# A change to a kernel

A Trainium2 kernel in raw Bass. Each change is traced through the code before it is run; then its result is given, and at the end why.

## The inputs

The reference program's inputs, by name, type and shape:

~~~text
x: float32 [4, 512, 64, 64]
L0_conv_norm_g: float32 [512]
L0_conv_norm_b: float32 [512]
L0_conv_in_proj_w: float32 [512, 128]
L0_conv_conv_w: float32 [256, 4]
L0_conv_conv_b: float32 [256]
L0_conv_x_proj_w: float32 [40, 256]
L0_conv_dt_proj_w: float32 [256, 8]
L0_conv_dt_proj_b: float32 [256]
L0_conv_A_log: float32 [256, 16]
L0_conv_D_param: float32 [256]
L0_conv_out_proj_w: float32 [128, 256]
L0_conv_proj_w: float32 [512, 512]
L0_conv_proj_b: float32 [512]
L0_conv_skip_scale: float32 [1]
L1_attn_Wq: float32 [512, 512]
L1_attn_bq: float32 [512]
L1_attn_Wk: float32 [512, 512]
L1_attn_bk: float32 [512]
L1_attn_Wv: float32 [512, 512]
L1_attn_bv: float32 [512]
L1_attn_Wo: float32 [512, 512]
L1_attn_bo: float32 [512]
L1_attn_temperature: float32 [1]
L1_ffn_weight: float32 [512, 512]
L1_ffn_bias: float32 [512]
~~~

## The kernel

This version passes the check below. Parts that the changes do not touch are left out, as marked.

~~~python
from contextlib import ExitStack
import numpy as np
import concourse.bass as bass
from concourse import mybir
F32 = mybir.dt.float32
BF16 = mybir.dt.bfloat16
ALU = mybir.AluOpType
ACT = mybir.ActivationFunctionType
P = 128
T = 512
KT = 4
NS = 16
NM = 2
# ... lines 14 to 16 left out
HR = 4
# ... lines 18 to 20 left out
def need(eng, sem, value):
    if isinstance(value, int) and value <= 0:
        return
    eng.wait_ge(sem, value)
def setup_stage(nc, io, k):
# ... lines 26 to 29 left out
    with ExitStack() as ctx:
        def sb(name, shape, dt=F32):
            return ctx.enter_context(nc.sbuf_tensor(name, shape, dt))
# ... lines 33 to 62 left out
        def _(sp):
            cols = lambda a: a.rearrange("(k p) -> p k", p=P)
            xp, n = io["x_proj_w"], 0
            NR = xp.shape[0] - 2 * NS
            loads = [
# ... lines 68 to 73 left out
                (k["b"][:, :], cols(io["norm_b"])), (k["pb"][:, :], cols(io["proj_b"])),
                (k["A"][:, :, :], io["A_log"].rearrange("(m p) s -> p m s", p=P)),
                (k["skip"][:, :], io["skip_scale"].rearrange("(a n) -> a n", a=1).broadcast_to([P, 1])),
# ... lines 77 to 80 left out
            for at in (0, 64, 96):
                sp.dma_start(raw_xp[at:at + 2 * NS, :], xp[NR:NR + 2 * NS, :]).then_inc(w_ld, 16)
# ... lines 83 to 93 left out
        def _(pool):
# ... lines 95 to 97 left out
            nc.gpsimd.memset(k["sel"][:, :, :], 0.0).then_inc(small, 1)
# ... lines 99 to 119 left out
            for n, (at, s0, one) in enumerate([(at, s0, one) for at in (0, 64, 96) for s0, one in ((0, 0.5), (NS, 1.0))]):
                pool.wait_ge(small, 5 + n)
                part = k["sel"][:, s0:s0 + NS, :]
                nc.gpsimd.affine_select(out=part, in_=part, compare_op=ALU.not_equal, fill=one, base=-at - s0,
                                        pattern=[[-1, NS], [0, P]], channel_multiplier=1).then_inc(small, 1)
# ... lines 125 to 136 left out
        def _(act):
            for n, (_, dst) in enumerate(turns):
                act.wait_ge(tr_ready, n + 1)
                scale = 0.5 if KT <= n < KT + NM else 1.0
                nc.scalar.activation(dst, tr[n % 2][:, :], ACT.Copy, scale=scale).then_inc(tr_copied, 1)
            act.wait_ge(w_ld, 16 * 17)
            act.wait_ge(consts, 8)
            nc.scalar.activation(k["A"][:, :, :], k["A"][:, :, :], ACT.Exp).then_inc(gn_act, 1)
            act.wait_ge(gn_act, 1)
            nc.scalar.activation(k["A"][:, :, :], k["A"][:, :, :], ACT.Copy, scale=-1.0).then_inc(gn_act, 1)
            nc.scalar.activation(k["cbh"][:, :], k["cb"][:, :], ACT.Copy, scale=0.5).then_inc(gn_act, 1)
            nc.scalar.activation(k["D"][:, :], k["D"][:, :], ACT.Copy, scale=0.5).then_inc(gn_act, 1)
# ... lines 149 to 151 left out
            nc.scalar.activation(k["gsc"][:, :], gv[:, :], ACT.Exp, scale=-0.5).then_inc(gn_act, 1)
        @block.vector
        def _(dve):
            dve.wait_ge(w_ld, 16 * 17)
            dve.wait_ge(consts, 8)
            for m in range(NM):
                for t in range(TAPS):
                    nc.vector.tensor_scalar(k["cdiag"][:, m, t, :], k["ident"][:, :], cw[:, m, t:t + 1],
                                            None, ALU.mult)
# ... lines 161 to 172 left out
            nc.vector.tensor_tensor(gv[:, :], ms[:, 0, :], ms[:, 0, :], ALU.mult).then_inc(ms_ready, 1)
# ... lines 174 to 178 left out
            nc.vector.tensor_tensor(gv[:, :], gm[:, 0, :], gm[:, 0, :], ALU.mult).then_inc(gn_step, 1)
# ... lines 180 to 182 left out
            nc.vector.scalar_tensor_tensor(out=k["gbi"][:, :], in0=gm[:, 0, :], scalar=-1.0,
                                           in1=k["gsc"][:, :], op0=ALU.mult, op1=ALU.mult)
def mamba_stage(nc, io, k, x1):
    x = io["x"]
    NBATCH, C, L = x.shape
    NT = L // T
    PAIRS = NBATCH // 2
    BODIES = NT * PAIRS
    CH = 2 * KT
    with ExitStack() as ctx:
        def sb(name, shape, dt=F32):
            return ctx.enter_context(nc.sbuf_tensor(name, shape, dt))
        def pb(name):
            return ctx.enter_context(nc.psum_tensor(name, [P, T], F32))
        def sem(name):
            return ctx.enter_context(nc.semaphore(name))
        xb = [sb(f"xb{j}", [P, KT, T]) for j in range(2)]
        xn = [sb(f"xn{j}", [P, KT, T]) for j in range(2)]
        sq = sb("sq", [P, KT, T])
        rs = sb("rs", [P, T])
# ... lines 203 to 209 stand in the diff
        rest = sb("rest", [P, T])
        parts = [sb(f"parts{j}", [P, T], BF16) for j in range(2)]
        ex = sb("ex", [P, NM, T])
        lnp = sb("lnp", [P, NM, T])
        lost = sb("lost", [P, T])
        rel = sb("rel", [P, NM, T])
        dt = [sb(f"dt{j}", [P, NM, T]) for j in range(2)]
        u = [sb(f"u{j}", [P, NM, T]) for j in range(2)]
        dbx = [sb(f"dbx{j}", [P, NM, T]) for j in range(2)]
# ... lines 219 to 228 stand in the diff
        P_ready, P_free, Q_ready, Q_free = sem("P_ready"), sem("P_free"), sem("Q_ready"), sem("Q_free")
        xg_ready, sq1_ready, rs1_ready, nm1_ready, xn_ready = (
            sem(s) for s in ("xg_ready", "sq1_ready", "rs1_ready", "nm1_ready", "xn_ready"))
        sq2_ready, rs2_ready, nm2_ready, yn_ready = (
            sem(s) for s in ("sq2_ready", "rs2_ready", "nm2_ready", "yn_ready"))
        ln_step = sem("ln_step")
        halo_in, halo_saved = sem("halo_in"), sem("halo_saved")
        xc_ready, zs_ready = sem("xc_ready"), sem("zs_ready")
        part_copied, rest_ready, parts_ready = sem("part_copied"), sem("rest_ready"), sem("parts_ready")
        abs_ready, ex_ready, ln_ready, lost_step, dt_ready, u_ready = (
            sem(s) for s in ("abs_ready", "ex_ready", "ln_ready", "lost_step", "dt_ready", "u_ready"))
        B_ready, C_ready, dbx_ready, cs_ready, dA_ready = (
            sem(s) for s in ("B_ready", "C_ready", "dbx_ready", "cs_ready", "dA_ready"))
        scan_done, st_saved, hc_ready, hc_used = (
            sem(s) for s in ("scan_done", "st_saved", "hc_ready", "hc_used"))
        y_used, yg_ready = sem("y_used"), sem("yg_ready")
        def prep_no(g, I, c, n):
            final = isinstance(I, int) and I == 2 * BODIES - 1
            return PREP * g + LN * (I + 1 + (c == KT - 1 and not final)) + n
        def ln1_no(I, n):
            return n if isinstance(I, int) and I == 0 else (PREP * KT + LN) * I - PREP + n
# ... lines 250 to 258 left out
        def bodies(eng, body):
            body(0, True, False)
            with eng.Fori(1, BODIES - 1) as i:
                body(i, False, False)
            body(BODIES - 1, False, True)
        def steps(i, first, last):
            for ch in range(CH):
                for s in range(NS):
                    yield (ch, s, CH * i + ch, 2 * i + ch // KT,
                           not (first and ch == 0), not (last and ch == CH - 1))
        @block.sync
        def _(sp):
# ... lines 271 to 280 left out
            with sp.Fori(0, BODIES - 1) as i:
# ... lines 282 to 284 left out
            for j in range(2):
                store(BODIES - 1, j)
        @block.tensor
        def _(pe):
            mm = nc.tensor.matmul
            def group(ready, free, n, bank, pairs):
                need(pe, free, n)
                last = len(pairs) - 1
                for a, (w, v) in enumerate(pairs):
                    ins = mm(bank[:, :], w, v, start=(a == 0), stop=(a == last))
# ... lines 295 to 297 left out
            def ln1(I, j, n):
                need(pe, *((xg_ready, KT * (I + 1)) if n == 0 else (sq1_ready, I + 1)))
                mean_of(P_ready, P_free, ln1_no(I, n), bP, xn[j] if n == 0 else sq)
            def prep(g, I, ch, n):
                c, j, q = ch % KT, ch // KT % 2, ch % 2
                no = prep_no(g, I, c, n)
                if n < 2:
                    if n == 0:
                        need(pe, xn_ready, KT * (I + 1))
                    group(P_ready, P_free, no, bP, [(k["w_in"][:, n * P:(n + 1) * P], xn[j][:, c, :])])
                elif n < 4:
                    m = n - 2
                    need(pe, P_free, prep_no(g, I, c, m) + 1)
                    need(pe, halo_in, g + 1)
                    group(P_ready, P_free, no, bP,
                          [(k["cdiag"][:, m, t, :], xi[:, m, t:t + T]) for t in range(TAPS)])
                elif n == 4:
                    need(pe, xc_ready, NM * (g + 1))
                    group(P_ready, P_free, no, bP, [(k["w_xp"][:, m, :], xc[q][:, m, :]) for m in range(NM)])
                else:
                    need(pe, P_free, prep_no(g, I, c, 4) + 1)
                    group(P_ready, P_free, no, bP, [(k["w_dt"][:, n - 5, :], dbc[:, :])])
            def gate(g, I, ch, m):
# ... lines 321 to 330 stand in the diff
                need(pe, hc_ready, NS * g + s + 1)
                for m in range(NM):
                    ins = mm(yp[m][:, :], k["ident"][:, :], hc[s % 2][:, m, :], start=(s == 0), stop=(s == NS - 1))
                ins.then_inc(hc_used, 1)
            def out(g, I):
                need(pe, yg_ready, g + 1)
# ... lines 337 to 350 left out
            def tail(s, g, I, c):
                if s == 1:
                    out(g, I)
                if c == KT - 1 and s in POST_PE:
                    post(I, POST_PE.index(s))
            def body(i, first, last):
                for ch, s, g, I, before, after in steps(i, first, last):
                    if s < NS - 2:
                        spread(NS * g + s + 2, s + 2, ch % 2)
                    elif after:
                        if s == NS - 2:
                            pe.wait_ge(parts_ready, g + 2)
                        spread(NS * g + s + 2, s + 2 - NS, (ch + 1) % 2)
                    if s >= 2:
                        total(g, s - 2)
                    if before:
                        tail(s, g - 1, 2 * i + (ch - 1) // KT, (ch - 1) % KT)
                    if after and s in PREP_PE:
                        prep(g + 1, 2 * i + (ch + 1) // KT, ch + 1, PREP_PE.index(s))
# ... lines 370 to 373 left out
                    if s == NS - 1:
                        total(g, NS - 2)
                        total(g, NS - 1)
            for n in range(LN):
                ln1(0, 0, n)
            for n in range(PREP):
                prep(0, 0, 0, n)
# ... lines 381 to 384 left out
            for s in range(NS):
                tail(s, CH * BODIES - 1, 2 * BODIES - 1, KT - 1)
        @block.scalar
        def _(act):
            A = nc.scalar.activation
            def ln1_scale(i, j, I, c):
                if c == 0:
                    act.wait_ge(x_ld[j], 16 * (i + 1))
                    if not (isinstance(I, int) and I < 2):
                        need(act, Q_free, out_no(KT * (I - 1) - 1, I - 2) + 1)
                at = bass.ds(i % PAIRS * (2 * KT) + j * KT + c, 1)
                A(xn[j][:, c, :], xb[j][:, c, :], ACT.Identity, scale=k["gsc"][:, at],
                  bias=k["gbi"][:, at]).then_inc(xg_ready, 1)
            def ln1_square(I, j):
                act.wait_ge(P_free, ln1_no(I, 0) + 1)
                if not (isinstance(I, int) and I < 2):
                    need(act, Q_ready, post_no(I - 2, 1) + 1)
                A(sq[:, :, :], xn[j][:, :, :], ACT.Square).then_inc(sq1_ready, 1)
            def rstd(ready, free, n, bank, done):
                act.wait_ge(ready, n + 1)
                A(rs[:, :], bank[:, :], ACT.Ln, bias=k["eps"][:, :]).then_inc(free, 1)
                act.wait_ge(free, n + 1)
                A(rs[:, :], rs[:, :], ACT.Exp, scale=-0.5).then_inc(done, 1)
            def affine(v, src, n, c, done):
                act.wait_ge(src, n)
                A(v[:, c, :], v[:, c, :], ACT.Identity, scale=k["g"][:, c:c + 1],
                  bias=k["b"][:, c:c + 1]).then_inc(done, 1)
            def prep(g, I, ch, n):
                no = prep_no(g, I, ch % KT, n)
                q = ch % 2
                act.wait_ge(P_ready, no + 1)
                if n < 2:
                    if n == 0:
                        need(act, halo_saved, g)
                    A(xi[:, n, HALO:], bP[:, :], ACT.Copy).then_inc(P_free, 1)
# ... lines 420 to 441 stand in the diff
            def softplus(g):
                act.wait_ge(ex_ready, NM * (g + 1))
                need(act, dt_ready, g)
                A(lnp[:, :, :], ex[:, :, :], ACT.Ln, bias=1.0).then_inc(ln_ready, 1)
# ... lines 446 to 457 stand in the diff
                        act.wait_ge(Q_free, post_no(I, 0) + 1)
                        need(act, P_ready, ln1_no(I, 1) + 1)
                        A(sq[:, :, :], y2[:, :, :], ACT.Square).then_inc(sq2_ready, 1)
                    if s == 5:
                        rstd(Q_ready, Q_free, post_no(I, 1), bQ, rs2_ready)
                    if s in (8, 9):
                        for a in range(2):
                            affine(y2, nm2_ready, I + 1, 2 * (s - 8) + a, yn_ready)
            def body(i, first, last):
                for ch, s, g, I, before, after in steps(i, first, last):
                    n = NS * g + s
                    decay(n, s, ch % 2, 0, g)
                    decay(n, s, ch % 2, 1, g)
                    if s < NS - 1 or after:
                        c_copy(n + 1, (s + 1) % HR)
                    if before:
# ... lines 474 to 479 stand in the diff
                        gate(g, I, Z_ACT.index(s))
                    more = not (last and ch >= KT)
                    j = (ch // KT + 1) % 2
                    if ch % KT == 1 and more:
                        if s in (5, 6, 7, 9):
                            ln1_scale(i + (ch // KT), j, I + 1, (5, 6, 7, 9).index(s))
                        if s == 13:
                            ln1_square(I + 1, j)
                        if s == 14:
                            rstd(P_ready, P_free, ln1_no(I + 1, 1), bP, rs1_ready)
                    if ch % KT == 2 and s in (2, 5, 6, 9) and more:
                        affine(xn[j], nm1_ready, I + 2, (2, 5, 6, 9).index(s), xn_ready)
            for c in range(KT):
                ln1_scale(0, 0, 0, c)
            ln1_square(0, 0)
            rstd(P_ready, P_free, ln1_no(0, 1), bP, rs1_ready)
            for c in range(KT):
# ... lines 497 to 502 stand in the diff
            for s in range(NS):
                tail(s, CH * BODIES - 1, 2 * BODIES - 1, KT - 1)
        @block.vector
        def _(dve):
            tt = nc.vector.tensor_tensor
            stt = nc.vector.scalar_tensor_tensor
            def centre(ready, free, n, bank, v):
                dve.wait_ge(ready, n + 1)
                tt(v[:, :, :], v[:, :, :], bank[:, :].unsqueeze(1).broadcast_to([P, KT, T]), ALU.subtract)\
                    .then_inc(free, 1)
            def prep(g, I, ch, n):
                no = prep_no(g, I, ch % KT, n)
                q = ch % 2
                if n in (2, 3):
                    m = n - 2
                    dve.wait_ge(P_free, no + 1)
                    stt(out=xc[q][:, m, :], in0=th[:, m, :], scalar=1.0, in1=xc[q][:, m, :],
                        op0=ALU.add, op1=ALU.mult).then_inc(xc_ready, 1)
                elif n >= 5:
                    m = n - 5
                    step = 2 * (NM * g + m)
                    dve.wait_ge(ex_ready, NM * g + m + 1)
                    nc.vector.tensor_scalar(lost[:, :], ex[:, m, :], 1.0, -1.0, ALU.add, ALU.add)\
                        .then_inc(lost_step, 1)
                    dve.wait_ge(lost_step, step + 1)
                    tt(lost[:, :], ex[:, m, :], lost[:, :], ALU.subtract).then_inc(lost_step, 1)
                    need(dve, dt_ready, g)
                    dve.wait_ge(lost_step, step + 2)
                    stt(out=rel[:, m, :], in0=bP[:, :], scalar=k["dtb"][:, m:m + 1], in1=lost[:, :],
                        op0=ALU.add, op1=ALU.max).then_inc(P_free, 1)
            def gate(g, I, m):
# ... lines 534 to 541 stand in the diff
            def split_last(g, q):
                dve.wait_ge(part_copied, 2 * g + 2)
                tt(parts[q][96:P, :], rest[96:P, :], parts[q][96:P, :], ALU.subtract).then_inc(parts_ready, 1)
            def drive(n, s, q, g):
                if s == 0:
# ... lines 547 to 553 stand in the diff
                need(dve, st_saved, n - HR + 1)
# ... lines 555 to 568 stand in the diff
                    dve.wait_ge(y_used, NM * (g + 1))
                    dve.wait_ge(zs_ready, NM * (g + 1))
                    if not (isinstance(g, int) and g == 0):
                        need(dve, Q_ready, out_no(g - 1, I if c else I - 1) + 1)
                    stt(out=yg[:, :, :], in0=yt[:, :, :], scalar=0.5, in1=zs[:, :, :],
                        op0=ALU.mult, op1=ALU.mult).then_inc(yg_ready, 1)
                if s == 2:
                    dve.wait_ge(Q_ready, out_no(g, I) + 1)
                    stt(out=y2[:, c, :], in0=xn[j][:, c, :], scalar=k["skip"][:, :], in1=bQ[:, :],
                        op0=ALU.mult, op1=ALU.add).then_inc(Q_free, 1)
                if c == KT - 1:
                    if s == 3:
                        dve.wait_ge(Q_free, post_no(I, 0))
                        centre(Q_ready, Q_free, post_no(I, 0), bQ, y2)
                    if s in (10, 11, 12, 13):
                        o = s - 10
                        no = post_no(I, LN + o)
                        dve.wait_ge(Q_ready, no + 1)
                        stt(out=xb[j][:, o, :], in0=bQ[:, :], scalar=k["pb"][:, o:o + 1], in1=xb[j][:, o, :],
                            op0=ALU.add, op1=ALU.add).then_inc(Q_free, 1)
            def body(i, first, last):
                for ch, s, g, I, before, after in steps(i, first, last):
                    n = NS * g + s
                    if s < NS - 1:
                        drive(n + 1, s + 1, ch % 2, g)
                    elif after:
                        drive(n + 1, 0, (ch + 1) % 2, g + 1)
                    scans(n, s, i % PAIRS * CH + ch)
                    if before:
                        tail(s, g - 1, 2 * i + (ch - 1) // KT, (ch - 1) % CH)
# ... lines 599 to 606 stand in the diff
                    if ch % KT == 1 and s == 12 and not (last and ch >= KT):
                        centre(P_ready, P_free, ln1_no(I + 1, 0), bP, xn[(ch // KT + 1) % 2])
# ... lines 609 to 620 stand in the diff
            def scaled(v, rsem, I, done):
                pool.wait_ge(rsem, I + 1)
                tt(v[:, :, :], v[:, :, :], rs[:, :].unsqueeze(1).broadcast_to([P, KT, T]), ALU.mult)\
                    .then_inc(done, 1)
            def halo(at):
                return k["halo"][:, bass.ds(at, 1), :, :].rearrange("p a m t -> p (a m) t")
            def prep_waits(s, g, I, c):
                if s == 1:
                    if not (isinstance(g, int) and g == 0):
                        pool.wait_ge(P_ready, prep_no(g - 1, I if c else I - 1, (c - 1) % KT, 3) + 1)
                        pool.wait_ge(halo_saved, g)
# ... lines 632 to 652 stand in the diff
                need(pool, dA_ready, NM * NS * (g - 1))
                tt(dt[q][:, :, :], lnp[:, :, :], rel[:, :, :], ALU.add).then_inc(dt_ready, 1)
                pool.wait_ge(dt_ready, g + 1)
                need(pool, dbx_ready, NS * (g - 1))
                tt(u[q][:, :, :], dt[q][:, :, :], xc[q][:, :, :], ALU.mult).then_inc(u_ready, 1)
            def weigh(n, s, at):
                pool.wait_ge(cs_ready, n + 1)
                need(pool, hc_used, n - 1)
                pool.wait_ge(scan_done, NM * (n + 1))
                tt(hc[s % 2][:, :, :], h[s % HR][:, :, :], cs[s % HR][:, :].unsqueeze(1).broadcast_to([P, NM, T]),
                   ALU.mult).then_inc(hc_ready, 1)
                kept = k["state"][:, bass.ds(at, 1), :].rearrange("p a (m s) -> p (a m) s", m=NM)
                nc.gpsimd.tensor_copy(kept[:, :, s:s + 1], h[s % HR][:, :, T - 1:T]).then_inc(st_saved, 1)
            def body(i, first, last):
                for ch, s, g, I, before, after in steps(i, first, last):
                    at = i % PAIRS * CH + ch
                    nxt = at + 1 if ch < CH - 1 else (i + 1) % PAIRS * CH
                    I1 = 2 * i + (ch + 1) // KT
                    if after:
# ... lines 672 to 678 stand in the diff
                        step_size(g + 1, I1, (ch + 1) % KT, (ch + 1) % 2)
# ... lines 680 to 688 stand in the diff
NU_COLS = 128
HEADS = 8
PAIR = 16
QKV = 12
OF = 8
ROUND = 1.5 * 2 ** 23
# ... lines 695 to 721 left out
def attention_stage(nc, io, x1, out):
# ... lines 723 to 725 left out
    with ExitStack() as ctx:
        def sb(name, shape, dt=F32):
            return ctx.enter_context(nc.sbuf_tensor(name, shape, dt))
        def pb(name):
            return ctx.enter_context(nc.psum_tensor(name, [P, T], F32))
# ... lines 731 to 758 left out
        bl = pb("a_bl")
        pr = [pb("a_pr0"), pb("a_pr1")]
        bc, bg = pb("a_bc"), pb("a_bg")
        wb = [pb("a_wb0"), pb("a_wb1")]
# ... lines 763 to 776 left out
        def lnA_no(U, n):
            return n if isinstance(U, int) and U == 0 else 4 * U - LN + n
        def lnB_no(i, n):
            return 4 * i + (LN if isinstance(i, int) and i == NU - 1 else 2 * LN) + n
        def qkv_no(U, a):
            return a // 2 + (0 if isinstance(U, int) and U == 0 else 10 * U - OF // 2)
        def of_no(i, a):
            return 10 * i + (QKV // 2 if isinstance(i, int) and i == NU - 1 else QKV) + a // 2
# ... lines 785 to 792 left out
        def _(sp):
# ... lines 794 to 802 left out
            loads = [
# ... lines 804 to 813 left out
                (rtemp[:, :], io["attn_temperature"].rearrange("(a n) -> a n", a=1).broadcast_to([P, 1])),
# ... lines 815 to 819 left out
            def body(i, j, more):
                if more and not (isinstance(i, int) and i == NU - 2):
# ... lines 822 to 831 left out
        def _(pe):
            mm = nc.tensor.matmul
            def accumulate(bank, pairs):
                last = len(pairs) - 1
                for a, (wt, mv) in enumerate(pairs):
                    ins = mm(bank, wt, mv, start=(a == 0), stop=(a == last))
# ... lines 838 to 878 left out
            def feature_sums(U):
# ... lines 880 to 883 left out
                for at, src in ((0, q), (32, kx)):
                    for n in range(NB):
                        for c in range(KT):
                            row = at + n * HEADS + 2 * c
                            pairs.append((put[:, P - row:2 * P - row], src[:, c, n * W:(n + 1) * W]))
                accumulate(bg[:, W:2 * W], pairs)
            def dots(U, c):
                pe.wait_ge(prd_ready, KT * U + c + 1)
                for a in range(PAIR):
                    row = a * HEADS + 2 * c
                    ins = mm(bg[:, 0:W], put[:, P - row:2 * P - row], prd[c % 2][:, a, :],
# ... lines 895 to 917 left out
            def spread_w(i, c):
                if c == 0:
                    pe.wait_ge(w_ready, i + 1)
                for n in range(NB):
                    no = PAIR * i + NB * c + n
                    need(pe, wb_free, no - 1 if c or n else no)
                    for s in range(NB):
                        ins = mm(wb[n % 2][:, s * W:(s + 1) * W], spread[:, c, n * NB + s, :], w[:, :],
# ... lines 926 to 964 left out
            mm(bc[:, 0:2], M["mean"], fsum[:, :], start=True, stop=True).then_inc(fw_pe, 1)
# ... lines 966 to 975 left out
        def _(act):
            A = nc.scalar.activation
            def squareA(U):
                act.wait_ge(l_free, lnA_no(U, 0) + 1)
                if not (isinstance(U, int) and U == 0):
                    act.wait_ge(l_ready, lnA_no(U, 0))
                A(sq[:, :, :], qn[:, :, :], ACT.Square).then_inc(sqa, 1)
            def rstd(no, done, used, count):
                act.wait_ge(l_ready, no + 1)
                need(act, used, count)
                A(rs[:, :], bl[:, :], ACT.Ln, bias=eps[:, :]).then_inc(l_free, 1)
                act.wait_ge(l_free, no + 1)
                A(rs[:, :], rs[:, :], ACT.Exp, scale=-0.5).then_inc(done, 1)
            def qkv(U, a):
                b, o = a % 2, a % KT
                act.wait_ge(pr_ready[b], qkv_no(U, a) + 1)
                if a < 2 * KT:
                    if o == 0:
                        need(act, g_free, U)
                    A((q if a < KT else kx)[:, o, :], pr[b][:, :], ACT.Tanh, scale=0.5,
                      bias=(bqh if a < KT else bkh)[:, o:o + 1]).then_inc(pr_free[b], 1)
                else:
                    need(act, wb_free, PAIR * (U - 1) + NB * (o + 1))
                    A(v[:, o, :], pr[b][:, :], ACT.Identity, bias=bias["bv"][:, o:o + 1]).then_inc(pr_free[b], 1)
            def take_dots(U):
                act.wait_ge(prd_used, KT * (U + 1))
                need(act, w_ready, U)
                A(gs[:, :, :].rearrange("p a t -> p (a t)"), bg[:, 0:2 * W], ACT.Copy).then_inc(g_free, 1)
            def body(i, j, more):
# ... lines 1005 to 1009 left out
                A(al[:, :], csk[:, :], ACT.Tanh, scale=0.5).then_inc(al_ready, 1)
# ... lines 1011 to 1013 left out
                A(e[:, :], mx[:, :], ACT.Exp).then_inc(e_ready, 1)
# ... lines 1015 to 1018 left out
                A(sq[:, :, :], xf[:, :, :], ACT.Square).then_inc(sqb, 1)
# ... lines 1020 to 1022 left out
                for o in range(KT):
# ... lines 1024 to 1026 left out
                    A(y[:, o, :], pr[b][:, :], ACT.Identity, bias=bias["bf"][:, o:o + 1]).then_inc(pr_free[b], 1)
            act.wait_ge(w_ld, 16 * 15)
            A(bqh[:, :], bias["bq"][:, :], ACT.Copy, scale=0.5).then_inc(fw_act, 1)
            A(bkh[:, :], bias["bk"][:, :], ACT.Copy, scale=0.5).then_inc(fw_act, 1)
            act.wait_ge(fw, 5)
            A(y[:, :, :], wf[:, :, :], ACT.Sign, bias=fneg[:, :]).then_inc(fw_act, 1)
# ... lines 1033 to 1040 left out
        def _(dve):
            tt, ts, stt = nc.vector.tensor_tensor, nc.vector.tensor_scalar, nc.vector.scalar_tensor_tensor
            def centre(no, dst, src):
                dve.wait_ge(l_ready, no + 1)
                tt(dst[:, :, :], src[:, :, :], bl[:, :].unsqueeze(1).broadcast_to([P, KT, T]), ALU.subtract)\
                    .then_inc(l_free, 1)
            def centreA(U, j):
                if not (isinstance(U, int) and U == 0):
# ... lines 1049 to 1052 left out
            def sigmoid(U, a0, dst, done):
                for b in range(2):
                    dve.wait_ge(pr_free[b], qkv_no(U, a0 + 2 + b) + 1)
                ts(dst[:, :, :], dst[:, :, :], 0.5, 0.5, ALU.mult, ALU.add).then_inc(done, 1)
            def products(U, c):
# ... lines 1058 to 1060 left out
                for n in range(NB):
                    ins = tt(prd[c % 2][:, n * NB:(n + 1) * NB, :],
                             q[:, c, n * W:(n + 1) * W].unsqueeze(1).broadcast_to([P, NB, W]),
                             kx[:, c, :].rearrange("p (s t) -> p s t", s=NB), ALU.mult)
                ins.then_inc(prd_ready, 1)
            def chain(i, n):
                dve.wait_ge(c_ready, KT * i + n + 1)
                step = 7 * i
                if n == 0:
# ... lines 1070 to 1074 left out
                    tt(tk[:, :, :].rearrange("p a t -> p (a t)"), rec[:, :, :].rearrange("p a t -> p (a t)"),
                       bc[:, 2 * W:4 * W], ALU.mult).then_inc(c_free, 1)
                elif n == 1:
# ... lines 1078 to 1081 left out
                    ts(z[:, :], z[:, :], 1.0, rtemp[:, 0:1], ALU.min, ALU.mult).then_inc(csk_ready, 1)
                elif n == 2:
                    need(dve, e_ready, i)
                    dve.wait_ge(csk_ready, 2 * i + 2)
                    tt(mx[:, :], z[:, :], bc[:, 0:W], ALU.max).then_inc(c_step, 1)
                    dve.wait_ge(c_step, step + 3)
                    tt(mx[:, :], mx[:, :], bc[:, W:2 * W], ALU.max).then_inc(c_step, 1)
                    dve.wait_ge(c_step, step + 4)
                    tt(mx[:, :], mx[:, :], bc[:, 2 * W:3 * W], ALU.max).then_inc(c_free, 1)
                    dve.wait_ge(c_free, KT * i + 3)
                    tt(mx[:, :], z[:, :], mx[:, :], ALU.subtract).then_inc(zz_ready, 1)
                    dve.wait_ge(al_ready, i + 1)
                    stt(out=w1[:, :], in0=al[:, :], scalar=1.0, in1=rec[:, 1, :], op0=ALU.add, op1=ALU.mult)\
                        .then_inc(c_step, 1)
                else:
                    dve.wait_ge(e_ready, i + 1)
                    stt(out=w2[:, :], in0=gs[:, 0, :], scalar=0.5 * C, in1=e[:, :], op0=ALU.mult, op1=ALU.mult)\
# ... lines 1099 to 1101 left out
                    tt(w2[:, :], w1[:, :], w2[:, :], ALU.mult).then_inc(c_step, 1)
                    dve.wait_ge(c_step, step + 7)
                    dve.wait_ge(c_free, KT * i + 4)
                    if not (isinstance(i, int) and i == 0):
                        dve.wait_ge(wb_ready, PAIR * i)
                    tt(w[:, :], w2[:, :], rsum[:, :], ALU.mult).then_inc(w_ready, 1)
            def weigh(i, c):
                for n in range(NB):
# ... lines 1110 to 1115 left out
                    tt(prod[n % 2][:, :, :].rearrange("p s t -> p (s t)"), wb[n % 2][:, :], v[:, c, :], ALU.mult)\
# ... lines 1117 to 1125 left out
            def quantise(i):
# ... lines 1127 to 1131 left out
                ts(qd[:, :, :], qd[:, :, :], 7.0, ROUND, ALU.mult, ALU.add).then_inc(y_step, 1)
                dve.wait_ge(y_step, 2 * i + 2)
                ts(qd[:, :, :], qd[:, :, :], ROUND, 1.0 / 7.0, ALU.subtract, ALU.mult).then_inc(qd_ready, 1)
            def body(i, j, more):
# ... lines 1136 to 1151 left out
                if not (isinstance(i, int) and i == 0):
# ... lines 1153 to 1166 left out
            ts(fmean[:, :], bc[:, 0:2], 1.0 / C, None, ALU.mult).then_inc(fw, 1)
            dve.wait_ge(fw, 4)
            ts(fneg[:, :], fmean[:, 0:1], -1.0, None, ALU.mult).then_inc(fw, 1)
            nc.vector.reciprocal(rtemp[:, :], rtemp[:, :]).then_inc(fw, 1)
            dve.wait_ge(fw_act, 3)
            tt(y[:, :, :], y[:, :, :], wf[:, :, :], ALU.subtract).then_inc(fw, 1)
            dve.wait_ge(fw, 7)
            tt(y[:, :, :], wf[:, :, :], y[:, :, :], ALU.add).then_inc(fw, 1)
            dve.wait_ge(fw, 8)
            ts(wf[:, :, :], y[:, :, :], fmean[:, 1:2], None, ALU.mult).then_inc(fw, 1)
# ... lines 1177 to 1184 left out
        def _(pool):
            tt = nc.gpsimd.tensor_tensor
            def scaled(v_, rsem, n, done):
                pool.wait_ge(rsem, n)
                tt(v_[:, :, :], v_[:, :, :], rs[:, :].unsqueeze(1).broadcast_to([P, KT, T]), ALU.mult)\
                    .then_inc(done, 1)
            def prepareA(U, j):
                scaled(qn, rsa, U + 1, qn_ready)
                pool.wait_ge(qn_ready, U + 1)
                tt(X[j][:, :, :], X[j][:, :, :], qn[:, :, :], ALU.add).then_inc(r1_ready, 1)
            def add_up(i, c):
                for n in range(NB):
# ... lines 1197 to 1200 left out
                    tt(half[:, :, :], pr_[:, 0:2, :], pr_[:, 2:4, :], ALU.add).then_inc(half_ready, 1)
                    pool.wait_ge(half_ready, no + 1)
                    tt(up[:, c, n, :], half[:, 0, :], half[:, 1, :], ALU.add).then_inc(up_ready, 1)
            def finish(i):
                pool.wait_ge(qd_ready, i + 1)
                for o in range(KT):
                    tt(qd[:, o, :], qd[:, o, :], y[:, o, :], ALU.subtract).then_inc(ste_step, 1)
                pool.wait_ge(ste_step, 2 * KT * i + KT)
                for o in range(KT):
                    tt(qd[:, o, :], y[:, o, :], qd[:, o, :], ALU.add).then_inc(ste_step, 1)
                pool.wait_ge(ste_step, 2 * KT * (i + 1))
                for o in range(KT):
                    tt(qd[:, o, :], t2[:, o, :], qd[:, o, :], ALU.add).then_inc(res_ready, 1)
            def body(i, j, more):
                if more:
                    prepareA(i + 1, 1 - j)
                if not (isinstance(i, int) and i == 0):
# ... lines 1218 to 1225 left out
def constants(nc, ctx, NBATCH, C):
    def sb(name, shape, dt=F32):
        return ctx.enter_context(nc.sbuf_tensor(name, shape, dt))
    NX = NBATCH * KT
    return {
        "w_in": sb("w_in", [P, KT * P]), "w_xp": sb("w_xp", [P, NM, P]), "w_dt": sb("w_dt", [P, NM, P]),
        "w_out": sb("w_out", [P, NM, P]), "w_proj": sb("w_proj", [P, KT, C]),
        "cdiag": sb("cdiag", [P, NM, TAPS, P]), "sel": sb("sel", [P, 2 * NS, P], BF16),
# ... lines 1234 to 1236 left out
        "g": sb("g", [P, KT]), "b": sb("b", [P, KT]), "pb": sb("pb", [P, KT]), "skip": sb("skip", [P, 1]),
        "A": sb("A", [P, NM, NS]), "gsc": sb("gsc", [P, NX]), "gbi": sb("gbi", [P, NX]),
# ... lines 1239 to 1275 left out
~~~

## The check

Each version is built for the chip and then run in the instruction-level simulator with its race detector on. The run must end, and the outputs must be finite and agree with the reference within bounds. A version can fail by a data race, a semaphore race, a deadlock, NaN or inf, wrong values, a read of memory that it has not written, or a refusal by the build. The simulator fills memory that was never written with NaN and refuses most reads of bytes that still belong to an earlier tile.

## Change 1, to the kernel above

~~~diff
--- before.py
+++ after.py
@@ -203,7 +203,7 @@
         y2 = sb("y2", [P, KT, T])
         xi = sb("xi", [P, NM, HALO + T])
         th = sb("th", [P, NM, T])
-        tz = sb("tz", [P, NM, T])
+        tz = th
         xc = [sb(f"xc{j}", [P, NM, T]) for j in range(2)]
         zs = sb("zs", [P, NM, T])
         dbc = sb("dbc", [P, T])
@@ -219,10 +219,10 @@
         h = [sb(f"h{j}", [P, NM, T]) for j in range(HR)]
         cs = [sb(f"cs{j}", [P, T]) for j in range(HR)]
         hc = [sb(f"hc{j}", [P, NM, T]) for j in range(2)]
-        yt = sb("yt", [P, NM, T])
+        yt = ex
         yg = sb("yg", [P, NM, T])
-        dA = [pb(f"dA{m}") for m in range(NM)]
-        bB, bC = pb("bB"), pb("bC")
+        dA = [sb(f"dA{j}", [P, NM, T]) for j in range(2)]
+        bB, bC = [pb(f"bB{j}") for j in range(2)], [pb(f"bC{j}") for j in range(2)]
         yp = [pb(f"yp{m}") for m in range(NM)]
         bP, bQ = pb("bP"), pb("bQ")
         x_ld, x_st = [sem("xb_ld0"), sem("xb_ld1")], [sem("xb_st0"), sem("xb_st1")]
@@ -321,10 +321,10 @@
                 group(Q_ready, Q_free, z_no(g, I, m), bQ,
                       [(k["w_in"][:, (NM + m) * P:(NM + m + 1) * P], xn[ch // KT][:, ch % KT, :])])
             def spread(n, s, q):
-                need(pe, dbx_ready, n)
-                mm(bB[:, :], k["sel"][:, s, :], parts[q][:, :], start=True, stop=True).then_inc(B_ready, 1)
-                need(pe, cs_ready, n)
-                mm(bC[:, :], k["sel"][:, NS + s, :], parts[q][:, :], start=True, stop=True).then_inc(C_ready, 1)
+                need(pe, dbx_ready, n - 1)
+                mm(bB[s % 2][:, :], k["sel"][:, s, :], parts[q][:, :], start=True, stop=True).then_inc(B_ready, 1)
+                need(pe, cs_ready, n - 1)
+                mm(bC[s % 2][:, :], k["sel"][:, NS + s, :], parts[q][:, :], start=True, stop=True).then_inc(C_ready, 1)
             def total(g, s):
                 if s == 0:
                     need(pe, y_used, NM * g)
@@ -420,22 +420,32 @@
                 elif n < 4:
                     m = n - 2
                     need(act, xc_ready, NM * g + m)
+                    need(act, zs_ready, NM * (g - 1))
                     if not (isinstance(g, int) and g < 2):
                         need(act, y_used, NM * (g - 1))
                     A(xc[q][:, m, :], bP[:, :], ACT.Identity, bias=k["cb"][:, m:m + 1]).then_inc(ln_step, 1)
                     A(th[:, m, :], bP[:, :], ACT.Tanh, scale=0.5, bias=k["cbh"][:, m:m + 1]).then_inc(P_free, 1)
                 elif n == 4:
                     need(act, rest_ready, g)
+                    if not (isinstance(g, int) and g < 2):
+                        need(act, C_ready, NS * (g - 1))
+                    A(parts[q][:, :], bP[:, :], ACT.Copy).then_inc(part_copied, 1)
                     A(dbc[:, :], bP[:, :], ACT.Copy).then_inc(P_free, 1)
                 else:
                     m = n - 5
                     need(act, ln_ready, g)
+                    need(act, yg_ready, g - 1)
                     A(ex[:, m, :], bP[:, :], ACT.Abs, bias=k["dtb"][:, m:m + 1]).then_inc(abs_ready, 1)
                     act.wait_ge(abs_ready, NM * g + m + 1)
                     A(ex[:, m, :], ex[:, m, :], ACT.Exp, scale=-1.0).then_inc(ex_ready, 1)
+            def second_part(g, q):
+                act.wait_ge(rest_ready, g + 1)
+                A(parts[q][:, :], rest[:, :], ACT.Copy).then_inc(part_copied, 1)
             def gate(g, I, m):
                 act.wait_ge(Q_ready, z_no(g, I, m) + 1)
                 need(act, zs_ready, NM * g + m)
+                if not (isinstance(g, int) and g == 2 * KT * BODIES - 1):
+                    act.wait_ge(xc_ready, NM * (g + 2))
                 need(act, yg_ready, g)
                 A(zs[:, m, :], bQ[:, :], ACT.Copy).then_inc(ln_step, 1)
                 A(tz[:, m, :], bQ[:, :], ACT.Tanh, scale=0.5).then_inc(Q_free, 1)
@@ -446,12 +456,12 @@
             def decay(n, s, q, m, g):
                 if s == 0 and m == 0:
                     act.wait_ge(dt_ready, g + 1)
-                need(act, scan_done, NM * n + m - 1)
-                A(dA[m][:, :], dt[q][:, m, :], ACT.Exp, scale=k["A"][:, m, s:s + 1]).then_inc(dA_ready, 1)
+                need(act, scan_done, NM * (n - 2) + m + 1)
+                A(dA[s % 2][:, m, :], dt[q][:, m, :], ACT.Exp, scale=k["A"][:, m, s:s + 1]).then_inc(dA_ready, 1)
             def c_copy(n, r):
                 act.wait_ge(C_ready, n + 1)
                 need(act, hc_ready, n - HR + 1)
-                A(cs[r][:, :], bC[:, :], ACT.Copy).then_inc(cs_ready, 1)
+                A(cs[r][:, :], bC[r % 2][:, :], ACT.Copy).then_inc(cs_ready, 1)
             def tail(s, g, I, c, end=False):
                 if c == KT - 1:
                     if s == 4:
@@ -474,6 +484,8 @@
                         tail(s, g - 1, 2 * i + (ch - 1) // KT, (ch - 1) % KT)
                     if after and s in PREP_ACT:
                         prep(g + 1, 2 * i + (ch + 1) // KT, ch + 1, PREP_ACT.index(s))
+                    if after and s == 10:
+                        second_part(g + 1, (ch + 1) % 2)
                     if after and s == 11:
                         softplus(g + 1)
                     if s in Z_ACT:
@@ -497,6 +509,7 @@
                 affine(xn[0], nm1_ready, 1, c, xn_ready)
             for n in range(PREP):
                 prep(0, 0, 0, n)
+            second_part(0, 0)
             softplus(0)
             c_copy(0, 0)
             bodies(act, body)
@@ -534,8 +547,9 @@
                 dve.wait_ge(Q_free, z_no(g, I, m) + 1)
                 stt(out=zs[:, m, :], in0=tz[:, m, :], scalar=1.0, in1=zs[:, m, :],
                     op0=ALU.add, op1=ALU.mult).then_inc(zs_ready, 1)
-            def split_rest(g, q):
+            def split_rest(g, I, c, q):
                 dve.wait_ge(part_copied, 2 * g + 1)
+                dve.wait_ge(P_free, prep_no(g, I, c, 4) + 1)
                 need(dve, parts_ready, g)
                 stt(out=rest[:, :], in0=parts[q][:, :], scalar=k["later"][:, :], in1=dbc[:, :],
                     op0=ALU.mult, op1=ALU.add).then_inc(rest_ready, 1)
@@ -547,7 +561,7 @@
                     dve.wait_ge(u_ready, g + 1)
                 dve.wait_ge(B_ready, n + 1)
                 need(dve, scan_done, NM * (n - 1))
-                tt(dbx[s % 2][:, :, :], u[q][:, :, :], bB[:, :].unsqueeze(1).broadcast_to([P, NM, T]), ALU.mult)\
+                tt(dbx[s % 2][:, :, :], u[q][:, :, :], bB[s % 2][:, :].unsqueeze(1).broadcast_to([P, NM, T]), ALU.mult)\
                     .then_inc(dbx_ready, 1)
             def scans(n, s, at):
                 dve.wait_ge(dbx_ready, n + 1)
@@ -555,14 +569,15 @@
                 for m in range(NM):
                     dve.wait_ge(dA_ready, NM * n + m + 1)
                     start = k["state"][:, bass.ds(at, 1), m * NS + s:m * NS + s + 1].rearrange("p a b -> p (a b)")
-                    nc.vector.tensor_tensor_scan(h[s % HR][:, m, :], dA[m][:, :], dbx[s % 2][:, m, :], start,
+                    nc.vector.tensor_tensor_scan(h[s % HR][:, m, :], dA[s % 2][:, m, :], dbx[s % 2][:, m, :], start,
                                                  ALU.mult, ALU.add).then_inc(scan_done, 1)
-            def tail(s, g, I, ch):
+            def tail(s, g, I, ch, end=False):
                 j, q, c = ch // KT, ch % 2, ch % KT
                 if s == 0:
                     gate(g, I, 1)
                 if s == 1:
                     dve.wait_ge(hc_used, NS * (g + 1))
+                    dve.wait_ge(ln_ready, g + 1 if end else g + 2)
                     for m in range(NM):
                         stt(out=yt[:, m, :], in0=xc[q][:, m, :], scalar=k["D"][:, m:m + 1], in1=yp[m][:, :],
                             op0=ALU.mult, op1=ALU.add).then_inc(y_used, 1)
@@ -599,8 +614,8 @@
                     if after and s in PREP_DVE[2:]:
                         prep(g + 1, 2 * i + (ch + 1) // KT, ch + 1, PREP_DVE.index(s))
                     if after and s == 8:
-                        split_rest(g + 1, (ch + 1) % 2)
-                    if after and s == 10:
+                        split_rest(g + 1, 2 * i + (ch + 1) // KT, (ch + 1) % KT, (ch + 1) % 2)
+                    if after and s == 12:
                         split_last(g + 1, (ch + 1) % 2)
                     if s == NS - 1:
                         gate(g, I, 0)
@@ -609,12 +624,12 @@
             centre(P_ready, P_free, ln1_no(0, 0), bP, xn[0])
             for n in range(PREP):
                 prep(0, 0, 0, n)
-            split_rest(0, 0)
+            split_rest(0, 0, 0, 0)
             split_last(0, 0)
             drive(0, 0, 0, 0)
             bodies(dve, body)
             for s in range(NS):
-                tail(s, CH * BODIES - 1, 2 * BODIES - 1, CH - 1)
+                tail(s, CH * BODIES - 1, 2 * BODIES - 1, CH - 1, end=True)
         @block.gpsimd
         def _(pool):
             tt = nc.gpsimd.tensor_tensor
@@ -632,21 +647,11 @@
                 if s == 4:
                     pool.wait_ge(P_free, prep_no(g, I, c, 1) + 1)
                     pool.wait_ge(halo_in, g + 1)
-                if s == 8:
-                    pool.wait_ge(P_free, prep_no(g, I, c, 4) + 1)
-                    need(pool, cs_ready, NS * (g - 1))
-                if s == 9:
-                    pool.wait_ge(rest_ready, g + 1)
-            def prep(s, g, c, at):
-                p = parts[c % 2]
+            def prep(s, g, at):
                 if s == 1:
                     nc.gpsimd.tensor_copy(xi[:, :, 0:HALO], halo(at)).then_inc(halo_in, 1)
                 if s == 4:
                     nc.gpsimd.tensor_copy(halo(at), xi[:, :, T:T + HALO]).then_inc(halo_saved, 1)
-                if s == 8:
-                    nc.gpsimd.tensor_copy(p[:, :], dbc[:, :]).then_inc(part_copied, 1)
-                if s == 9:
-                    nc.gpsimd.tensor_copy(p[:, :], rest[:, :]).then_inc(part_copied, 1)
             def step_size(g, I, c, q):
                 pool.wait_ge(ln_ready, g + 1)
                 pool.wait_ge(P_free, prep_no(g, I, c, 6) + 1)
@@ -672,7 +677,7 @@
                         prep_waits(s, g + 1, I1, (ch + 1) % KT)
                     weigh(NS * g + s, s, at)
                     if after:
-                        prep(s, g + 1, (ch + 1) % KT, nxt)
+                        prep(s, g + 1, nxt)
                     if s == 6 and ch % KT == 0 and before:
                         scaled(y2, rs2_ready, I - 1, nm2_ready)
                     if after and s == 12:
@@ -680,9 +685,9 @@
                     if ch % KT == 1 and s == 15 and not (last and ch >= KT):
                         scaled(xn[(ch // KT + 1) % 2], rs1_ready, I + 1, nm1_ready)
             scaled(xn[0], rs1_ready, 0, nm1_ready)
-            for s in (1, 4, 8, 9):
+            for s in (1, 4):
                 prep_waits(s, 0, 0, 0)
-                prep(s, 0, 0, 0)
+                prep(s, 0, 0)
             step_size(0, 0, 0, 0)
             bodies(pool, body)
             scaled(y2, rs2_ready, 2 * BODIES - 1, nm2_ready)
~~~

### Trace

1. Hunks in order.
 - `tz = th`: the gate's tanh buffer becomes the conv tanh buffer.
 - `yt = ex`; `dA` moves from two PSUM banks to two SBUF tiles [P,NM,T]; `bB` and `bC` get two banks each.
 - `spread`: banks by `s % 2`, waits loosened to `n - 1`.
 - ACT `prep`: new waits on `zs_ready`, `C_ready`, `yg_ready`; first copy into `parts[q]`. New `second_part`. ACT `gate`: new wait on `xc_ready`.
 - `decay` and `c_copy`: new indices, and a new `scan_done` count.
 - ACT body: `second_part` at s == 10, and in the prologue.
 - DVE: `split_rest` also waits on `P_free`; `drive` and `scans` index by `s % 2`; `tail` waits on `ln_ready`; `split_last` moves from 10 to 12.
 - GpSimd: both part copies and their waits go.

2. Space and operands. PSUM before: dA 2, bB 1, bC 1, yp 2, bP, bQ = 8 banks. After: bB 2, bC 2, yp 2, bP, bQ = 8. SBUF: one [P,2,512] fp32 tile is 4096 bytes; two are added, `tz` and `yt` go, so growth is 0. The aliases match in shape and dtype. `drive` has `u` in SBUF and one PSUM input. The scan now reads two SBUF inputs, both from partition 0, so one start quadrant, which avoids the different-quadrant hazard in the Trainium skill's VectorE page. The new ACT copy reads PSUM and writes bf16 to SBUF, where the narrow-write rule for PSUM does not apply.

3. Do the B and C banks get overwritten early? `spread(n)` writes bank n % 2 after `dbx_ready` reaches n-1, that is, after drive n-2. n=2 waits for 1: drive 0 has read bB[0]. n=17 (s=1 of chunk 1) waits for 16: drive 15 has read bB[1]. NS is even, so s and n agree in parity. For C, `cs_ready >= n-1` means copy n-2 is done. `c_copy(n + 1, (s + 1) % HR)` uses `r % 2`; HR = 4 keeps the parity, and s=15 gives r=0 with n+1 even. Reader and writer name the same bank.

4. dA. `need(act, scan_done, NM * (n - 2) + m + 1)`: n=0 gives -3 and -2, n=1 gives -1 and 0, all skipped; n=2, m=0 gives 1, exactly scan (0,0). n=16, m=1 gives 30, scan 14 half 1. The scan waits for `dA_ready >= NM*n+m+1` before reading the same half. The reuse distance is two and the count covers it. ACT may now lead further: `cs` is held by `hc_ready >= n-3`, and GpSimd holds `dt[q]` by `dA_ready >= 32*(g-1)`. Neither relied on ACT lagging.

5. Is th/tz overwritten while DVE reads? Prep(g) writes `th` after `zs_ready >= 2*(g-1)`, both gates through g-2. Prep(g) runs inside chunk g-1, before that chunk's gates if the hidden Z_ACT steps come late. The reverse direction: gate(g) waits `xc_ready >= 2*(g+2)`, so both DVE products of prep(g+1) have read `th`. For g=0 that is 4: preps 0 and 1. The last chunk, 8*BODIES-1, is an int equal to `2 * KT * BODIES - 1`, so it skips the wait. The one before it waits for the total produced.

6. Can those two waits lock? ACT gate(g,0) needs DVE prep(g+1,3), so ACT's own prep 3 must precede Z_ACT[0]. The values of `Z_ACT`, `PREP_ACT` and `PREP_DVE` are left out. What is printed: gate(g,1) needs `zs_ready >= 2g+1`, made by DVE at s=15 after scan 15, which needs decay 15; so Z_ACT[1] must be 15. The PE and ACT gate share bQ with posts that DVE takes at 10 to 13, which suggests gate 0 is late too. Prep 4 feeds `split_rest` at 8, so prep 3 is early. The order looks free of a cycle; the exact numbers stay unseen.

7. yt/ex. DVE tail for g-1, in chunk g at s=1, waits `ln_ready >= g+1`: softplus(g), issued by ACT in chunk g-1 at s=11, has read `ex`. DVE's own reads for the lost term are covered by its own `dve.wait_ge(lost_step, step + 2)`, and `rel`'s `P_free` for step 6 precedes the next use. ACT prep(g+1) at n=5 waits `yg_ready >= g`: the yg operation of g-1 has read `yt`. For g+1=1 the value is 0 and no yt was written yet. At the end, g=last waits `g + 1`, exactly the number of softplus calls; with g+2 it would never arrive, and `end=True` is passed.

8. The parts chain. ACT prep 4 of g writes `parts[q]` after `C_ready >= 16*(g-1)`, so all C matmuls of g-2 are complete, and B matmuls precede them in PE order (the Trainium skill's TensorE page: MATMULs complete in program order). `part_copied` goes to 2g+1. `split_rest` needs that and `P_free` of prep 4, which rides on the following `dbc` write; so both operands exist. Its arguments for g+1, `2 * i + (ch + 1) // KT` and `(ch + 1) % KT`, match those of prep. ch=7 gives I=2i+2, c=0. `second_part` waits `rest_ready >= g+1`, after DVE read the old part, then increments to 2g+2. `split_last` waits for that. PE waits `parts_ready >= g+2`, which follows both ACT writes. The next `split_rest` waits `parts_ready >= g`, so `rest` is free on ACT's side too. The old `dbc` is protected by `rest_ready >= g` and by the PE queue: its group 4 follows the earlier dt matmuls.

9. Two ACT reads of bP share one `P_free`, on the second. Does PE overwrite under the first? The Trainium skill calls ScalarE's queue strict FIFO, and the increment comes from the second engine instruction, issued behind the first on the same datapath. No overlap with PE follows.

10. Deadlock by the moved steps. ACT at 10 waits DVE's 8. DVE reaches 8 with decays up to 8, which ACT has issued, and B of 9, issued by PE at 7. `split_rest` waits ACT prep 4, which must come before ACT's 10; the old GpSimd copy at 8 and DVE's wait at 8 (old decay 10 needed scan 9 half 0) forced ACT's prep 4 to 9 or sooner. DVE at 12 needs `second_part` at 10. PE at 14 waits DVE's 12; scan 12 needs `st_saved` 9, hence weigh 8, `hc_used` 7, total 6, PE step 8. All behind. Prologue: DVE finishes preps 5 and 6 (ACT has done its own first), then `split_rest`, then ACT `second_part`, then softplus. PE's first spreads are in left-out lines; the body starting at n=2 implies 0 and 1 there, and looser waits cannot block them.

11. Removed GpSimd waits. `step_size` still waits `ln_ready` and `P_free` of prep 6; that follows group 4, which waited `xc_ready`, so `xc` is complete. The halo copies keep their own waits. `prep(s, g, at)` matches both calls.

12. Weighing. Every alias and bank has a wait in both directions with matching counts. The riskiest new access is ACT's tanh into `tz`, now `th`, closed by `act.wait_ge(xc_ready, NM * (g + 2))` one way and `need(act, zs_ready, NM * (g - 1))` the other. The remaining doubt is a cycle through the unseen step tables. The forecast is a pass.

Verdict before the run: it passes the check (chance of passing: 86 in 100).

### Result

The version passed the check.

## Why change 1 passed

A near version deadlocked:

~~~text
DeadlockException: Deadlock detected!
simulate(): machine quiescent with 47 timeline(s) still parked — deadlock:
  core 0 I-10687: parked on SemWait { wait: SyncWait { sync_type: semaphore, id: 149, ant_name: Some("dA_ready"), wait_mode: sem_ge_imm, wait_value: Some(9), wait_reg: None }, receive_overhead_ns: 7 }
  core 0 I-18160: parked on SemWait { wait: SyncWait { sync_type: semaphore, id: 153, ant_name: Some("hc_used"), wait_mode: sem_ge_imm, wait_value: Some(3), wait_reg: None }, receive_overhead_ns: 8 }
[cut]
~~~

From that version to this one (the hunks that bear on the fault; 9 others are left out):

~~~diff
--- before.py
+++ after.py
@@ -421,5 +421,5 @@
                     m = n - 2
                     need(act, xc_ready, NM * g + m)
-                    need(act, zs_ready, NM * g)
+                    need(act, zs_ready, NM * (g - 1))
                     if not (isinstance(g, int) and g < 2):
                         need(act, y_used, NM * (g - 1))
@@ -428,12 +428,18 @@
                 elif n == 4:
                     need(act, rest_ready, g)
+                    if not (isinstance(g, int) and g < 2):
+                        need(act, C_ready, NS * (g - 1))
+                    A(parts[q][:, :], bP[:, :], ACT.Copy).then_inc(part_copied, 1)
                     A(dbc[:, :], bP[:, :], ACT.Copy).then_inc(P_free, 1)
                 else:
                     m = n - 5
                     need(act, ln_ready, g)
-                    need(act, yg_ready, g)
+                    need(act, yg_ready, g - 1)
                     A(ex[:, m, :], bP[:, :], ACT.Abs, bias=k["dtb"][:, m:m + 1]).then_inc(abs_ready, 1)
                     act.wait_ge(abs_ready, NM * g + m + 1)
                     A(ex[:, m, :], ex[:, m, :], ACT.Exp, scale=-1.0).then_inc(ex_ready, 1)
+            def second_part(g, q):
+                act.wait_ge(rest_ready, g + 1)
+                A(parts[q][:, :], rest[:, :], ACT.Copy).then_inc(part_copied, 1)
             def gate(g, I, m):
                 act.wait_ge(Q_ready, z_no(g, I, m) + 1)
@@ -568,4 +578,5 @@
                 if s == 1:
                     dve.wait_ge(hc_used, NS * (g + 1))
+                    dve.wait_ge(ln_ready, g + 1 if end else g + 2)
                     for m in range(NM):
                         stt(out=yt[:, m, :], in0=xc[q][:, m, :], scalar=k["D"][:, m:m + 1], in1=yp[m][:, :],
~~~

The easiest break is the shared tanh tile `tz = th`, which needs ordering both ways without a cycle. ACT's gate(g) waits `act.wait_ge(xc_ready, NM * (g + 2))`, so conv prep g+1 must come first. That prep must not wait for gate g in return. The passing `need(act, zs_ready, NM * (g - 1))` asks prep g+1 only for gates through g-1.

The near version had `need(act, zs_ready, NM * g)`. Prep 1, issued inside chunk 0, then needs `zs_ready` 2, both gates of chunk 0. ACT's gate 0 needs `xc_ready` 4, which includes prep 1, and DVE's gate for m=0 comes only after scan 15. The cycle exists wherever the step tables put prep.

The message fits: `dA_ready` 9 is scan 4, half 0, so decays 0 to 3 were done and ACT most likely stopped in prep 1. `hc_used` 3 is GpSimd's weigh 4, starved by PE, likely behind `P_free`. The printed part does not name ACT's own wait.

`need(act, yg_ready, g)` was a second cycle: prep 1 needs yg 0, made in chunk 1. The loosened `g - 1` stays safe because the tail now waits `ln_ready` g+2 before writing `yt`, so softplus g+1 has read `ex`. The rule comes from the code.

On a chip. No chip run of this version is shown, and a pass in the simulator leaves that open.

The trace in hindsight. The forecast was right. Steps 5 to 7 decided it: the opposed waits on `th` and `ex`, each with its count. Step 6 rested on left-out lines: the `Z_ACT`, `PREP_ACT` and `PREP_DVE` values, and "suggests gate 0 is late too" was a guess. Its derivation that `Z_ACT[1]` must be 15 is sound. Step 10 took the PE's first spreads from left-out lines. The run settles both doubts about a cycle, for the simulator. Step 7 checked the safety of `yg_ready >= g` for prep g+1 but did not ask whether it could lock: in chunk g it needs the yg of g-1, made at DVE's s=1 of that chunk, after a wait for softplus g, already issued in chunk g-1, so no cycle follows.

To carry over. When two buffers that alternate in a pipelined kernel are merged into one, write both opposing waits with their chunk numbers and check that the work issued a chunk ahead waits only for uses its own engine can already have passed.
